# Folding the attention layer's query/key and value/output projections into two precomputed weight products

A Trainium2 kernel in Tile, reviewed for correctness before it was run.

## The reference

~~~python
import numpy as np
import jax
import jax.numpy as jnp
def _softmax(x, axis=-1):
    return jax.nn.softmax(x, axis=axis)
def _gelu(x):
    return jax.nn.gelu(x, approximate=True)
def _silu(x):
    return jax.nn.silu(x)
def _sigmoid(x):
    return jax.nn.sigmoid(x)
def _layernorm(x, axis=-1, eps=1e-5):
    m = jnp.mean(x, axis=axis, keepdims=True)
    v = jnp.var(x, axis=axis, keepdims=True)
    return (x - m) / jnp.sqrt(v + eps)
def _scatter_add(tgt, idx, src, axis=0):
    return tgt.at[idx].add(src)
def _segment_sum(src, seg, n):
    return jax.ops.segment_sum(src, seg, n)
kernel_name = 'mk_adj_preln_d4_adj_256_f066d0'
def setup_inputs(seed: int = 0):
    np.random.seed(seed)
    _w = jnp.asarray
    def _rec_inputs():
        import jax
        import jax.numpy as jnp
        _gk = jax.random.key(seed)
        x = -0.000125 + 0.9999 * jax.random.normal(jax.random.fold_in(_gk, 1), (128, 64, 256), jnp.float32)
        _a = jax.random.bernoulli(jax.random.fold_in(_gk, 2), 0.125, (64, 64))
        _a = jnp.logical_or(_a, jnp.swapaxes(_a, -1, -2))
        _a = jnp.logical_or(_a, jnp.eye(64, dtype=bool))
        _af = _a.astype(jnp.float32)
        _af = _af * jax.random.uniform(jax.random.fold_in(_gk, 3), (64, 64), jnp.float32, 0.05, 0.000488281)
        adj = _af
        return x, adj
    x, adj = _rec_inputs()
    def _L0_gnn_setup():
        import jax, jax.numpy as jnp
        import numpy as np
        B, T, D, H = (64, 2048, 256, 256)
        MAX_SKIP = 4
        def _lstm_last(Wih, Whh, bih, bhh, xs):
            N, _, Hd = xs.shape
            bias = bih + bhh
            def step(carry, x_t):
                h, c = carry
                g = x_t @ Wih.T + h @ Whh.T + bias
                i, f, gg, o = jnp.split(g, 4, axis=-1)
                c = jax.nn.sigmoid(f) * c + jax.nn.sigmoid(i) * jnp.tanh(gg)
                h = jax.nn.sigmoid(o) * jnp.tanh(c)
                return ((h, c), None)
            init = (jnp.zeros((N, Hd), xs.dtype), jnp.zeros((N, Hd), xs.dtype))
            (h_last, _), _ = jax.lax.scan(step, init, jnp.swapaxes(xs, 0, 1))
            return h_last
        key = jax.random.key(seed)
        ks = jax.random.split(key, 8)
        s = 0.05
        x = jax.random.normal(ks[0], (B, T, D), jnp.float32)
        adj = jax.random.uniform(ks[1], (T, T), jnp.float32) / T
        Wg0 = jax.random.normal(ks[2], (D, H), jnp.float32) * s
        bg0 = jnp.zeros((H,), jnp.float32)
        Wg1 = jax.random.normal(ks[3], (H, H), jnp.float32) * s
        bg1 = jnp.zeros((H,), jnp.float32)
        Wih = jax.random.normal(ks[4], (MAX_SKIP, 4 * H, H), jnp.float32) * s
        Whh = jax.random.normal(ks[5], (MAX_SKIP, 4 * H, H), jnp.float32) * s
        bih = jax.random.normal(ks[6], (MAX_SKIP, 4 * H), jnp.float32) * s
        bhh = jax.random.normal(ks[7], (MAX_SKIP, 4 * H), jnp.float32) * s
        return dict(x=x, adj=adj, Wg0=Wg0, bg0=bg0, Wg1=Wg1, bg1=bg1, Wih=Wih, Whh=Whh, bih=bih, bhh=bhh)
    _L0_gnn_all = _L0_gnn_setup()
    _L0_gnn_in = {k: v for k, v in _L0_gnn_all.items() if k in ('Wg0', 'bg0', 'Wg1', 'bg1', 'Wih', 'Whh', 'bih', 'bhh', )}
    del _L0_gnn_all
    def _L1_gnn_setup():
        import jax, jax.numpy as jnp
        import numpy as np
        EPS = 1e-05
        def _batchnorm(x, gamma, beta):
            mu = jnp.mean(x, axis=0)
            var = jnp.var(x, axis=0)
            return (x - mu) * jax.lax.rsqrt(var + EPS) * gamma + beta
        key = jax.random.key(seed)
        ks = jax.random.split(key, 4)
        b, n, d, h, o = (32, 2048, 256, 512, 256)
        features = jax.random.normal(ks[0], (b, n, d), dtype=jnp.float32)
        A = jax.random.uniform(ks[1], (n, n), dtype=jnp.float32)
        lim1 = float(np.sqrt(6.0 / (d + h)))
        W1 = jax.random.uniform(ks[2], (h, d), minval=-lim1, maxval=lim1, dtype=jnp.float32)
        b1 = jnp.zeros((h,), jnp.float32)
        lim2 = float(np.sqrt(6.0 / (h + o)))
        W2 = jax.random.uniform(ks[3], (o, h), minval=-lim2, maxval=lim2, dtype=jnp.float32)
        b2 = jnp.zeros((o,), jnp.float32)
        g1 = jnp.ones((h,), jnp.float32)
        be1 = jnp.zeros((h,), jnp.float32)
        g2 = jnp.ones((o,), jnp.float32)
        be2 = jnp.zeros((o,), jnp.float32)
        return {'features': features, 'A': A, 'W1': W1, 'b1': b1, 'g1': g1, 'be1': be1, 'W2': W2, 'b2': b2, 'g2': g2, 'be2': be2}
    _L1_gnn_all = _L1_gnn_setup()
    _L1_gnn_in = {k: v for k, v in _L1_gnn_all.items() if k in ('W1', 'b1', 'g1', 'be1', 'W2', 'b2', 'g2', 'be2', )}
    del _L1_gnn_all
    def _L2_gnn_setup():
        import jax, jax.numpy as jnp
        import numpy as np
        B, J, F_IN, F_OUT = (16384, 17, 256, 256)
        key = jax.random.key(seed)
        k1, k2, k3, k4 = jax.random.split(key, 4)
        gain = 1.414
        bound = gain * np.sqrt(6.0 / (F_IN + F_OUT))
        W = jax.random.uniform(k2, (3, F_IN, F_OUT), dtype=jnp.float32, minval=-bound, maxval=bound)
        stdv = 1.0 / np.sqrt(F_OUT)
        bias = jax.random.uniform(k4, (F_OUT,), dtype=jnp.float32, minval=-stdv, maxval=stdv)
        return {'x': jax.random.normal(k1, (B, J, F_IN), dtype=jnp.float32), 'W': W, 'adj': jax.random.uniform(k3, (J, J), dtype=jnp.float32), 'bias': bias}
    _L2_gnn_all = _L2_gnn_setup()
    _L2_gnn_in = {k: v for k, v in _L2_gnn_all.items() if k in ('W', 'bias', )}
    del _L2_gnn_all
    def _L3_gnn_setup():
        import jax, jax.numpy as jnp
        import numpy as np
        NEG = -1e+30
        key = jax.random.key(seed)
        ks = jax.random.split(key, 4)
        B, T, C = (4, 4096, 256)
        x = jax.random.normal(ks[0], (B, T, C), dtype=jnp.float32)
        adj_mask = jax.random.normal(ks[1], (T, T), dtype=jnp.float32)
        Wqkv = jax.random.normal(ks[2], (C, 3 * C), dtype=jnp.float32) * (1.0 / np.sqrt(C))
        Wo = jax.random.normal(ks[3], (C, C), dtype=jnp.float32) * (1.0 / np.sqrt(C))
        return {'x': x, 'adj_mask': adj_mask, 'Wqkv': Wqkv, 'Wo': Wo}
    _L3_gnn_all = _L3_gnn_setup()
    _L3_gnn_in = {k: v for k, v in _L3_gnn_all.items() if k in ('Wqkv', 'Wo', )}
    del _L3_gnn_all
    return {
        "x": x,
        "adj": adj,
        "L0_gnn_Wg0": _L0_gnn_in["Wg0"],
        "L0_gnn_bg0": _L0_gnn_in["bg0"],
        "L0_gnn_Wg1": _L0_gnn_in["Wg1"],
        "L0_gnn_bg1": _L0_gnn_in["bg1"],
        "L0_gnn_Wih": _L0_gnn_in["Wih"],
        "L0_gnn_Whh": _L0_gnn_in["Whh"],
        "L0_gnn_bih": _L0_gnn_in["bih"],
        "L0_gnn_bhh": _L0_gnn_in["bhh"],
        "L1_gnn_W1": _L1_gnn_in["W1"],
        "L1_gnn_b1": _L1_gnn_in["b1"],
        "L1_gnn_g1": _L1_gnn_in["g1"],
        "L1_gnn_be1": _L1_gnn_in["be1"],
        "L1_gnn_W2": _L1_gnn_in["W2"],
        "L1_gnn_b2": _L1_gnn_in["b2"],
        "L1_gnn_g2": _L1_gnn_in["g2"],
        "L1_gnn_be2": _L1_gnn_in["be2"],
        "L2_gnn_W": _L2_gnn_in["W"],
        "L2_gnn_bias": _L2_gnn_in["bias"],
        "L3_gnn_Wqkv": _L3_gnn_in["Wqkv"],
        "L3_gnn_Wo": _L3_gnn_in["Wo"],
    }
def reference(x, adj, L0_gnn_Wg0, L0_gnn_bg0, L0_gnn_Wg1, L0_gnn_bg1, L0_gnn_Wih, L0_gnn_Whh, L0_gnn_bih, L0_gnn_bhh, L1_gnn_W1, L1_gnn_b1, L1_gnn_g1, L1_gnn_be1, L1_gnn_W2, L1_gnn_b2, L1_gnn_g2, L1_gnn_be2, L2_gnn_W, L2_gnn_bias, L3_gnn_Wqkv, L3_gnn_Wo):
    import jax
    import jax.numpy as jnp
    def _L0_gnn_ref(x, adj, Wg0, bg0, Wg1, bg1, Wih, Whh, bih, bhh):
        import jax, jax.numpy as jnp
        import numpy as np
        B, T, D, H = (64, 2048, 256, 256)
        MAX_SKIP = 4
        def _lstm_last(Wih, Whh, bih, bhh, xs):
            N, _, Hd = xs.shape
            bias = bih + bhh
            def step(carry, x_t):
                h, c = carry
                g = x_t @ Wih.T + h @ Whh.T + bias
                i, f, gg, o = jnp.split(g, 4, axis=-1)
                c = jax.nn.sigmoid(f) * c + jax.nn.sigmoid(i) * jnp.tanh(gg)
                h = jax.nn.sigmoid(o) * jnp.tanh(c)
                return ((h, c), None)
            init = (jnp.zeros((N, Hd), xs.dtype), jnp.zeros((N, Hd), xs.dtype))
            (h_last, _), _ = jax.lax.scan(step, init, jnp.swapaxes(xs, 0, 1))
            return h_last
        h = jax.nn.relu(jnp.einsum('ts,bsh->bth', adj, x @ Wg0 + bg0))
        h = jax.nn.relu(jnp.einsum('ts,bsh->bth', adj, h @ Wg1 + bg1))
        Bv, Tv, Hd = h.shape
        for p in range(1, MAX_SKIP + 1):
            nw = Tv // p
            wins = h[:, :nw * p, :].reshape(Bv * nw, p, Hd)
            last = _lstm_last(Wih[p - 1], Whh[p - 1], bih[p - 1], bhh[p - 1], wins)
            idx = jnp.arange(nw) * p + (p - 1)
            h = h.at[:, idx, :].set(last.reshape(Bv, nw, Hd))
        return h
    def _L1_gnn_ref(features, A, W1, b1, g1, be1, W2, b2, g2, be2):
        import jax, jax.numpy as jnp
        import numpy as np
        EPS = 1e-05
        def _batchnorm(x, gamma, beta):
            mu = jnp.mean(x, axis=0)
            var = jnp.var(x, axis=0)
            return (x - mu) * jax.lax.rsqrt(var + EPS) * gamma + beta
        b, n, d = features.shape
        A_norm = A + jnp.eye(n, dtype=A.dtype)
        deg = jnp.sum(A_norm, axis=0) + jnp.sum(A_norm, axis=1) - jnp.diagonal(A_norm)
        dinv = jax.lax.rsqrt(deg)
        A_hat = A_norm * dinv[:, None] * dinv[None, :]
        agg = jnp.einsum('nm,bmd->bnd', A_hat, features)
        x = agg.reshape(-1, d)
        h = jax.nn.relu(_batchnorm(x @ W1.T + b1, g1, be1))
        out = h @ W2.T + b2
        out = _batchnorm(out, g2, be2)
        return out.reshape(b, n, -1)
    def _L2_gnn_ref(x, W, adj, bias):
        import jax, jax.numpy as jnp
        import numpy as np
        B, J, F_IN, F_OUT = (16384, 17, 256, 256)
        adj_0 = jnp.diag(jnp.diagonal(adj))
        adj_1 = jnp.triu(adj, k=1)
        adj_2 = jnp.tril(adj, k=-1)
        h = jnp.einsum('bjf,kfo->kbjo', x, W)
        out = jnp.einsum('ij,bjo->bio', adj_0, h[0]) + jnp.einsum('ij,bjo->bio', adj_1, h[1]) + jnp.einsum('ij,bjo->bio', adj_2, h[2])
        return out + bias[None, None, :]
    def _L3_gnn_ref(x, adj_mask, Wqkv, Wo):
        import jax, jax.numpy as jnp
        import numpy as np
        NEG = -1e+30
        B, T, C = x.shape
        qkv = x @ Wqkv
        q, k, v = jnp.split(qkv, 3, axis=-1)
        scale = 1.0 / jnp.sqrt(jnp.asarray(C, dtype=x.dtype))
        scores = jnp.einsum('btd,bsd->bts', q, k) * scale + adj_mask
        causal = jnp.tril(jnp.ones((T, T), dtype=bool))
        scores = jnp.where(causal, scores, NEG)
        attn = jax.nn.softmax(scores, axis=-1)
        y = jnp.einsum('bts,bsd->btd', attn, v)
        return y @ Wo
    h = jnp.maximum(_layernorm(x, axis=-1), 0.0)
    x = x + _L0_gnn_ref(h, adj, L0_gnn_Wg0, L0_gnn_bg0, L0_gnn_Wg1, L0_gnn_bg1, L0_gnn_Wih, L0_gnn_Whh, L0_gnn_bih, L0_gnn_bhh)
    h = jnp.maximum(_layernorm(x, axis=-1), 0.0)
    x = x + _L1_gnn_ref(h, adj, L1_gnn_W1, L1_gnn_b1, L1_gnn_g1, L1_gnn_be1, L1_gnn_W2, L1_gnn_b2, L1_gnn_g2, L1_gnn_be2)
    h = jnp.maximum(_layernorm(x, axis=-1), 0.0)
    x = x + _L2_gnn_ref(h, L2_gnn_W, adj, L2_gnn_bias)
    h = jnp.maximum(_layernorm(x, axis=-1), 0.0)
    x = x + _L3_gnn_ref(h, adj, L3_gnn_Wqkv, L3_gnn_Wo)
    return x
~~~

## The kernel before

This version passed the check below.

~~~python
from contextlib import ExitStack
import concourse.bass as bass
import concourse.tile as tile
from concourse import mybir
from concourse.bass import ts
from concourse.masks import make_identity
from concourse._compat import with_exitstack
F32 = mybir.dt.float32
AF = mybir.ActivationFunctionType
ALU = mybir.AluOpType
AX = mybir.AxisListType
P = 128
EPS = 1e-5
NEG = -1e30
@with_exitstack
def kernel_body(ctx: ExitStack, tc: tile.TileContext, a: dict, out: bass.AP):
    nc = tc.nc
    x = a["x"]
    B, T, D = x.shape
    NT = B * T
    KC = D // P
    SUP = 512
    NS = NT // SUP
    Q = SUP // P
    GRP = 2048
    NG = NT // GRP
    GB = GRP // T
    SG = GRP // SUP
    H1 = a["W1T"].shape[1]
    HC = H1 // P
    NL = a["WihT"].shape[0]
    G4 = a["WihT"].shape[2]
    NM = G4 // P
    assert T == 64 and D == 256 and NT % GRP == 0
    def rows(t):
        return t.rearrange("b t d -> (b t) d").rearrange("(s q p) d -> s p q d", p=P, q=Q)
    x_r, out_r = rows(x), rows(out)
    const = ctx.enter_context(tc.tile_pool(name="const", bufs=1))
    psum = ctx.enter_context(tc.tile_pool(name="psum", bufs=8, space=bass.MemoryType.PSUM))
    dram = ctx.enter_context(tc.tile_pool(name="dram", bufs=1, space=bass.MemoryType.DRAM))
    hpool = ctx.enter_context(tc.tile_pool(name="hpool", bufs=1))
    def bank():
        return psum.tile([P, 512], F32, tag="ps", name="ps")
    def load_const(name, src, shape):
        t = const.tile(shape, F32, tag=name, name=name)
        nc.scalar.dma_start(t, src)
        return t
    def row_bcast(name, src, n):
        t = const.tile([P, n], F32, tag=name, name=name)
        nc.scalar.dma_start(t, bass.AP(tensor=src.tensor, offset=src.offset, ap=[[0, P], [1, n]]))
        return t
    def weight(name, src):
        k, m = src.shape
        return load_const(name, src.rearrange("(c p) m -> p c m", p=P), [P, k // P, m])
    ident = const.tile([P, P], F32, tag="ident", name="ident")
    make_identity(nc, ident)
    ones = const.tile([P, P], F32, tag="ones", name="ones")
    nc.gpsimd.memset(ones, 1.0)
    mhalf = const.tile([P, 8], F32, tag="mhalf", name="mhalf")
    nc.gpsimd.memset(mhalf, -0.5)
    def block_diag(name, src):
        t = const.tile([P, P], F32, tag=name, name=name)
        nc.vector.memset(t, 0.0)
        for r in range(0, P, T):
            nc.scalar.dma_start(t[r : r + T, r : r + T], src)
        return t
    adj_bd = block_diag("adj_bd", a["adj"])
    adjT_bd = block_diag("adjT_bd", a["adjT"])
    wg0 = weight("wg0", a["Wg0"])
    bg0 = row_bcast("bg0", a["bg0"], D)
    wg1 = weight("wg1", a["Wg1"])
    bg1 = load_const("bg1", a["bg1"], [P, KC])
    bih = load_const("bih", a["bih"], [P, NL, NM])
    bhh = load_const("bhh", a["bhh"], [P, NL, NM])
    w1 = weight("w1", a["W1T"])
    w2 = weight("w2", a["W2T"])
    bn1 = load_const("bn1", a["bn1"], [P, 3, HC])
    bn2 = load_const("bn2", a["bn2"], [P, 3, KC])
    wl2 = [weight(f"wl2_{k}", a["W"][k]) for k in range(3)]
    bl2 = row_bcast("bl2", a["bias"], D)
    wqkv = weight("wqkv", a["Wqkv"])
    wo = weight("wo", a["Wo"])
    lbias = const.tile([P, NL, NM], F32, tag="lbias", name="lbias")
    nc.vector.tensor_add(lbias, bih, bhh)
    rs_col = const.tile([P, 1], F32, tag="rs_col", name="rs_col")
    nc.vector.reduce_sum(rs_col, adj_bd, axis=AX.X)
    rsb = const.tile([P, D], F32, tag="rsb", name="rsb")
    nc.vector.tensor_scalar_mul(rsb, bg0, rs_col)
    rs_row = const.tile([P, P], F32, tag="rs_row", name="rs_row")
    ps = bank()
    nc.tensor.matmul(ps[:, :P], ones, adjT_bd, start=True, stop=True)
    nc.vector.tensor_copy(rs_row, ps[:, :P])
    ahT = const.tile([P, P], F32, tag="ahT", name="ahT")
    scr = const.tile([P, P], F32, tag="scr", name="scr")
    deg = const.tile([P, 4], F32, tag="deg", name="deg")
    nc.vector.tensor_add(scr, adj_bd, ident)
    nc.vector.reduce_sum(deg[:, 0:1], scr, axis=AX.X)
    nc.vector.tensor_mul(scr, scr, ident)
    nc.vector.reduce_sum(deg[:, 1:2], scr, axis=AX.X)
    nc.vector.tensor_add(ahT, adjT_bd, ident)
    nc.vector.reduce_sum(deg[:, 2:3], ahT, axis=AX.X)
    nc.vector.tensor_add(deg[:, 0:1], deg[:, 0:1], deg[:, 2:3])
    nc.vector.tensor_sub(deg[:, 0:1], deg[:, 0:1], deg[:, 1:2])
    nc.gpsimd.tensor_tensor(deg[:, 3:4], deg[:, 0:1], mhalf[:, 0:1], ALU.pow)
    dd = const.tile([P, P], F32, tag="dd", name="dd")
    nc.vector.tensor_scalar_mul(dd, ident, deg[:, 3:4])
    ps = bank()
    nc.tensor.matmul(ps[:, :P], ones, dd, start=True, stop=True)
    nc.vector.scalar_tensor_tensor(ahT, ahT, deg[:, 3:4], ps[:, :P], op0=ALU.mult, op1=ALU.mult)
    adj3 = const.tile([P, 3, P], F32, tag="adj3", name="adj3")
    nc.vector.tensor_mul(adj3[:, 0, :], adjT_bd, ident)
    nc.gpsimd.affine_select(adj3[:, 1, :], adjT_bd, pattern=[[-1, P]], base=0, channel_multiplier=1,
                            compare_op=ALU.is_gt, fill=0.0)
    nc.gpsimd.affine_select(adj3[:, 2, :], adjT_bd, pattern=[[1, P]], base=0, channel_multiplier=-1,
                            compare_op=ALU.is_gt, fill=0.0)
    smask = const.tile([P, P], F32, tag="smask", name="smask")
    nc.gpsimd.affine_select(smask, adj_bd, pattern=[[-1, P]], base=0, channel_multiplier=1,
                            compare_op=ALU.is_ge, fill=NEG)
    nc.vector.memset(smask[T:P, 0:T], NEG)
    def bcast_q(t):
        return t[:, None, :].to_broadcast([P, Q, t.shape[1]])
    def layernorm_relu(pool, src):
        st = pool.tile([P, Q, 6], F32, tag="ln_st", name="ln_st")
        mv = pool.tile([P, Q, 2], F32, tag="ln_mv", name="ln_mv")
        rn = pool.tile([P, 2, Q], F32, tag="ln_rn", name="ln_rn")
        h = pool.tile([P, Q, D], F32, tag="ln_h", name="ln_h")
        for q in range(Q):
            nc.vector.bn_stats(st[:, q, :], src[:, q, :])
            nc.vector.bn_aggr(mv[:, q, :], st[:, q, :])
        nc.vector.tensor_scalar_add(rn[:, 0, :], mv[:, :, 1], EPS)
        nc.gpsimd.tensor_tensor(rn[:, 0, :], rn[:, 0, :], mhalf[:, :Q], ALU.pow)
        nc.vector.scalar_tensor_tensor(rn[:, 1, :], mv[:, :, 0], -1.0, rn[:, 0, :],
                                       op0=ALU.mult, op1=ALU.mult)
        for q in range(Q):
            nc.scalar.activation(h[:, q, :], src[:, q, :], AF.Relu,
                                 bias=rn[:, 1, q : q + 1], scale=rn[:, 0, q : q + 1])
        return h
    def aggregate(pool, h, mT, tag):
        g = pool.tile([P, KC, SUP], F32, tag=tag, name=tag)
        for c in range(KC):
            p_ = bank()
            for q in range(Q):
                nc.tensor.matmul(p_[:, ts(q, P)], h[:, q, ts(c, P)], mT, start=True, stop=True)
            nc.vector.tensor_copy(g[:, c, :], p_)
        return g
    def to_token_major(src, add, dst):
        for q2 in range(0, Q, 2):
            p_ = bank().rearrange("p (q d) -> p q d", q=2)
            for q in range(2):
                for c in range(KC):
                    nc.tensor.transpose(p_[:, q, ts(c, P)], src(c, q2 + q), ident)
            nc.vector.tensor_add(dst[:, q2 : q2 + 2, :], add[:, q2 : q2 + 2, :], p_)
    hT = [hpool.tile([P, KC, GRP], F32, tag=f"hT{g}", name=f"hT{g}") for g in range(NG)]
    def place(s):
        return hT[s // SG], (s % SG) * SUP
    with tc.tile_pool(name="pa", bufs=2) as pa, tc.tile_pool(name="pax", bufs=3) as pax:
        for s in range(NS):
            xt = pax.tile([P, Q, D], F32, tag="xt", name="xt")
            nc.sync.dma_start(xt, x_r[s])
            h = layernorm_relu(pa, xt)
            g0 = aggregate(pa, h, adjT_bd, "g0")
            h1 = pa.tile([P, Q, D], F32, tag="h1", name="h1")
            for q2 in range(0, Q, 2):
                p_ = bank().rearrange("p (q d) -> p q d", q=2)
                for q in range(2):
                    for c in range(KC):
                        nc.tensor.matmul(p_[:, q, :], g0[:, c, ts(q2 + q, P)], wg0[:, c, :],
                                         start=(c == 0), stop=(c == KC - 1))
                nc.vector.tensor_add(h1[:, q2 : q2 + 2, :], p_,
                                     rsb[:, None, :].to_broadcast([P, 2, D]))
            nc.scalar.activation(h1, h1, AF.Relu)
            g1 = aggregate(pa, h1, adjT_bd, "g1")
            dst, c0 = place(s)
            for o in range(KC):
                p_ = bank()
                for c in range(KC):
                    nc.tensor.matmul(p_, wg1[:, c, ts(o, P)], g1[:, c, :],
                                     start=(c == 0), stop=(c == KC - 1))
                t = pa.tile([P, SUP], F32, tag="h2", name="h2")
                nc.vector.scalar_tensor_tensor(
                    t.rearrange("p (q n) -> p q n", q=Q), bcast_q(rs_row), bg1[:, o : o + 1],
                    p_.rearrange("p (q n) -> p q n", q=Q), op0=ALU.mult, op1=ALU.add)
                nc.scalar.activation(dst[:, o, c0 : c0 + SUP], t, AF.Relu)
    with tc.tile_pool(name="lw", bufs=2) as lw, tc.tile_pool(name="lg", bufs=2) as lg, \
            tc.tile_pool(name="lh", bufs=3) as lh:
        for p in range(1, NL + 1):
            l = p - 1
            wih = lw.tile([P, KC, G4], F32, tag="wih", name="wih")
            nc.sync.dma_start(wih, a["WihT"][l].rearrange("(c p) m -> p c m", p=P))
            whh = None
            if p > 1:
                whh = lw.tile([P, KC, G4], F32, tag="whh", name="whh")
                nc.sync.dma_start(whh, a["WhhT"][l].rearrange("(c p) m -> p c m", p=P))
            nw = T // p
            nb = 1
            while 2 * nb * nw <= 512 and 2 * nb <= GB:
                nb *= 2
            N = nb * nw
            blocks = [(g, b) for g in range(NG) for b in range(0, GB, nb)]
            def cols(blk, c, j):
                g, b = blk
                v = hT[g][:, c, :].rearrange("p (b t) -> p b t", t=T)
                return v[:, b : b + nb, j : j + (nw - 1) * p + 1 : p]
            def step(blk, j, state):
                last = j == p - 1
                gate = {}
                for name, gi, fn in (("i", 0, AF.Sigmoid), ("g", 2, AF.Tanh),
                                     ("f", 1, AF.Sigmoid), ("o", 3, AF.Sigmoid)):
                    if name == "f" and j == 0:
                        continue
                    gt = lg.tile([P, KC, 512], F32, tag=f"g{name}", name=f"g{name}")
                    gate[name] = gt
                    for hc in range(KC):
                        m = gi * KC + hc
                        p_ = bank()
                        ops = [(wih, cols(blk, c, j), c) for c in range(KC)]
                        if j > 0:
                            ops += [(whh, state["h"][:, c, :N], c) for c in range(KC)]
                        for n, (w, r, c) in enumerate(ops):
                            o_ = p_[:, :N]
                            if n < KC:
                                o_ = o_.rearrange("p (b t) -> p b t", b=nb)
                            nc.tensor.matmul(o_, w[:, c, ts(m, P)], r,
                                             start=(n == 0), stop=(n == len(ops) - 1))
                        nc.scalar.activation(gt[:, hc, :N], p_[:, :N], fn,
                                             bias=lbias[:, l, m : m + 1])
                i_, g_, o_ = (gate[k][:, :, :N] for k in "igo")
                if j == 0:
                    cell = lg.tile([P, KC, 512], F32, tag="cell", name="cell")
                    state["c"] = cell
                    c_ = cell[:, :, :N]
                    nc.vector.tensor_mul(c_, i_, g_)
                else:
                    c_ = state["c"][:, :, :N]
                    nc.vector.tensor_mul(i_, i_, g_)
                    nc.vector.tensor_mul(c_, gate["f"][:, :, :N], c_)
                    nc.vector.tensor_add(c_, c_, i_)
                nc.scalar.activation(g_, c_, AF.Tanh)
                if not last:
                    hn = lh.tile([P, KC, 512], F32, tag="hn", name="hn")
                    nc.vector.tensor_mul(hn[:, :, :N], o_, g_)
                    state["h"] = hn
                else:
                    for c in range(KC):
                        nc.vector.tensor_mul(
                            cols(blk, c, j),
                            gate["o"][:, c, :N].rearrange("p (b t) -> p b t", b=nb),
                            gate["g"][:, c, :N].rearrange("p (b t) -> p b t", b=nb))
            for k in range(0, len(blocks), 2):
                pair = [(blk, {}) for blk in blocks[k : k + 2]]
                for j in range(p):
                    for blk, state in pair:
                        step(blk, j, state)
    x1d = [dram.tile([P, Q, D], F32, tag=f"x1d{s}", name=f"x1d{s}") for s in range(NS)]
    def bn_coeffs(pool, stats, nch, prm, name):
        mv = pool.tile([P, nch, 2], F32, tag=f"{name}mv", name=f"{name}mv")
        co = const.tile([P, 3, nch], F32, tag=f"{name}co", name=f"{name}co")
        for c in range(nch):
            nc.vector.bn_aggr(mv[:, c, :], stats[:, c, :, :].rearrange("p s k -> p (s k)"))
        nc.vector.tensor_scalar_add(co[:, 2, :], mv[:, :, 1], EPS)
        nc.gpsimd.tensor_tensor(co[:, 2, :], co[:, 2, :], mhalf[:, :nch], ALU.pow)
        nc.vector.tensor_mul(co[:, 0, :], co[:, 2, :], prm[:, 1, :])
        nc.vector.tensor_mul(co[:, 1, :], mv[:, :, 0], co[:, 0, :])
        nc.vector.tensor_sub(co[:, 1, :], prm[:, 2, :], co[:, 1, :])
        return co
    with tc.tile_pool(name="pz", bufs=1) as pz, tc.tile_pool(name="pb", bufs=2) as pb, \
            tc.tile_pool(name="pbx", bufs=3) as pbx:
        zb = [pz.tile([P, HC - KC, SUP], F32, tag=f"z{s}", name=f"z{s}") for s in range(NS)]
        st1 = pz.tile([P, HC, NS, 6], F32, tag="st1", name="st1")
        st2 = pz.tile([P, KC, NS, 6], F32, tag="st2", name="st2")
        def zslot(s, c):
            g, c0 = place(s)
            return g[:, c, c0 : c0 + SUP] if c < KC else zb[s][:, c - KC, :]
        for s in range(NS):
            g, c0 = place(s)
            xt = pbx.tile([P, Q, D], F32, tag="xt", name="xt")
            nc.sync.dma_start(xt, x_r[s])
            x1 = pbx.tile([P, Q, D], F32, tag="x1", name="x1")
            to_token_major(lambda c, q: g[:, c, c0 + q * P : c0 + (q + 1) * P], xt, x1)
            nc.sync.dma_start(x1d[s], x1)
            h = layernorm_relu(pb, x1)
            ag = aggregate(pb, h, ahT, "ag")
            for o in range(HC):
                p_ = bank()
                for c in range(KC):
                    nc.tensor.matmul(p_, w1[:, c, ts(o, P)], ag[:, c, :],
                                     start=(c == 0), stop=(c == KC - 1))
                z = zslot(s, o)
                nc.scalar.activation(z, p_, AF.Identity, bias=bn1[:, 0, o : o + 1])
                nc.vector.bn_stats(st1[:, o, s, :], z)
        co1 = bn_coeffs(pb, st1, HC, bn1, "bn1")
        for s in range(NS):
            for c in range(HC):
                z = zslot(s, c)
                nc.scalar.activation(z, z, AF.Relu, bias=co1[:, 1, c : c + 1],
                                     scale=co1[:, 0, c : c + 1])
            acc = []
            for o in range(KC):
                p_ = bank()
                acc.append(p_)
                for c in range(HC):
                    nc.tensor.matmul(p_, w2[:, c, ts(o, P)], zslot(s, c),
                                     start=(c == 0), stop=(c == HC - 1))
            for o in range(KC):
                y = zslot(s, o)
                nc.vector.tensor_scalar_add(y, acc[o], bn2[:, 0, o : o + 1])
                nc.vector.bn_stats(st2[:, o, s, :], y)
        co2 = bn_coeffs(pb, st2, KC, bn2, "bn2")
    with tc.tile_pool(name="pc", bufs=2) as pc, tc.tile_pool(name="pc1", bufs=1) as pc1:
        for s in range(NS):
            g, c0 = place(s)
            x1 = pc.tile([P, Q, D], F32, tag="x1", name="x1")
            nc.sync.dma_start(x1, x1d[s])
            y = g[:, :, c0 : c0 + SUP]
            for c in range(KC):
                nc.vector.tensor_scalar(y[:, c, :], y[:, c, :], co2[:, 0, c : c + 1],
                                        co2[:, 1, c : c + 1], op0=ALU.mult, op1=ALU.add)
            x2 = pc.tile([P, Q, D], F32, tag="x2", name="x2")
            to_token_major(lambda c, q: y[:, c, ts(q, P)], x1, x2)
            h = layernorm_relu(pc, x2)
            ag = pc1.tile([P, KC, 3, SUP], F32, tag="ag3", name="ag3", bufs=2)
            for q in range(Q):
                for c in range(KC):
                    p_ = bank()[:, : 3 * P]
                    nc.tensor.matmul(p_, h[:, q, ts(c, P)], adj3.rearrange("p k n -> p (k n)"),
                                     start=True, stop=True)
                    copy = nc.vector.tensor_copy if c else nc.scalar.copy
                    copy(ag[:, c, :, ts(q, P)], p_.rearrange("p (k n) -> p k n", k=3))
            x3 = pc.tile([P, Q, D], F32, tag="x3", name="x3")
            nc.gpsimd.tensor_add(x2, x2, bcast_q(bl2))
            for q2 in range(0, Q, 2):
                p_ = bank().rearrange("p (q d) -> p q d", q=2)
                for q in range(2):
                    for n in range(3 * KC):
                        c, k = divmod(n, 3)
                        nc.tensor.matmul(p_[:, q, :], ag[:, c, k, ts(q2 + q, P)], wl2[k][:, c, :],
                                         start=(n == 0), stop=(n == 3 * KC - 1))
                nc.vector.tensor_add(x3[:, q2 : q2 + 2, :], x2[:, q2 : q2 + 2, :], p_)
            h = layernorm_relu(pc, x3)
            h3T = pc.tile([P, KC, SUP], F32, tag="h3T", name="h3T")
            for c in range(KC):
                p_ = bank()
                for q in range(Q):
                    nc.tensor.transpose(p_[:, ts(q, P)], h[:, q, ts(c, P)], ident)
                nc.vector.tensor_copy(h3T[:, c, :], p_)
            qk = pc1.tile([P, 2 * KC, SUP], F32, tag="qk", name="qk")
            for o in range(2 * KC):
                p_ = bank()
                for c in range(KC):
                    nc.tensor.matmul(p_, wqkv[:, c, ts(o, P)], h3T[:, c, :],
                                     start=(c == 0), stop=(c == KC - 1))
                nc.scalar.copy(qk[:, o, :], p_)
            v = pc.tile([P, Q, D], F32, tag="v", name="v")
            for q2 in range(0, Q, 2):
                p_ = bank().rearrange("p (q d) -> p q d", q=2)
                for q in range(2):
                    for c in range(KC):
                        nc.tensor.matmul(p_[:, q, :], h3T[:, c, ts(q2 + q, P)],
                                         wqkv[:, c, 2 * D : 3 * D],
                                         start=(c == 0), stop=(c == KC - 1))
                nc.scalar.copy(v[:, q2 : q2 + 2, :], p_)
            p_ = bank()
            for q in range(Q):
                for c in range(KC):
                    nc.tensor.matmul(p_[:, ts(q, P)], qk[:, c, ts(q, P)], qk[:, KC + c, ts(q, P)],
                                     start=(c == 0), stop=(c == KC - 1))
            sc = pc.tile([P, Q, P], F32, tag="sc", name="sc")
            nc.vector.scalar_tensor_tensor(sc, p_.rearrange("p (q n) -> p q n", q=Q), D ** -0.5,
                                           bcast_q(smask), op0=ALU.mult, op1=ALU.add)
            mx = pc.tile([P, 3, Q], F32, tag="mx", name="mx")
            nc.vector.tensor_reduce(mx[:, 0, :], sc, AX.X, ALU.max, negate=True)
            for q in range(Q):
                nc.scalar.activation(sc[:, q, :], sc[:, q, :], AF.Exp, bias=mx[:, 0, q : q + 1],
                                     accum_out=mx[:, 1, q : q + 1])
            nc.vector.reciprocal(mx[:, 2, :], mx[:, 1, :])
            p_ = bank()
            for q in range(Q):
                nc.tensor.transpose(p_[:, ts(q, P)], sc[:, q, :], ident)
            eT = pc.tile([P, SUP], F32, tag="eT", name="eT")
            nc.vector.tensor_copy(eT, p_)
            yT = pc.tile([P, KC, SUP], F32, tag="yT", name="yT")
            for c in range(KC):
                p_ = bank()
                for q in range(Q):
                    nc.tensor.matmul(p_[:, ts(q, P)], v[:, q, ts(c, P)], eT[:, ts(q, P)],
                                     start=True, stop=True)
                nc.scalar.copy(yT[:, c, :], p_)
            for q2 in range(0, Q, 2):
                p_ = bank().rearrange("p (q d) -> p q d", q=2)
                for q in range(2):
                    for c in range(KC):
                        nc.tensor.matmul(p_[:, q, :], yT[:, c, ts(q2 + q, P)], wo[:, c, :],
                                         start=(c == 0), stop=(c == KC - 1))
                for q in range(2):
                    nc.vector.scalar_tensor_tensor(x3[:, q2 + q, :], p_[:, q, :],
                                                   mx[:, 2, q2 + q : q2 + q + 1],
                                                   x3[:, q2 + q, :], op0=ALU.mult, op1=ALU.add)
            nc.sync.dma_start(out_r[s], x3)
def kernel(x, adj, L0_gnn_Wg0, L0_gnn_bg0, L0_gnn_Wg1, L0_gnn_bg1, L0_gnn_Wih, L0_gnn_Whh,
           L0_gnn_bih, L0_gnn_bhh, L1_gnn_W1, L1_gnn_b1, L1_gnn_g1, L1_gnn_be1, L1_gnn_W2,
           L1_gnn_b2, L1_gnn_g2, L1_gnn_be2, L2_gnn_W, L2_gnn_bias, L3_gnn_Wqkv, L3_gnn_Wo):
    import numpy as np
    import concourse.bacc as bacc
    from concourse.bass_utils import run_bass_kernel_spmd as run
    def cols(v):
        v = np.asarray(v)
        v = v.reshape(*v.shape[:-1], -1, P)
        return np.moveaxis(v, -1, 0)
    laid = {
        "x": x, "adj": adj, "adjT": np.asarray(adj).T,
        "Wg0": L0_gnn_Wg0, "bg0": L0_gnn_bg0, "Wg1": L0_gnn_Wg1, "bg1": cols(L0_gnn_bg1),
        "WihT": np.asarray(L0_gnn_Wih).transpose(0, 2, 1),
        "WhhT": np.asarray(L0_gnn_Whh).transpose(0, 2, 1),
        "bih": cols(L0_gnn_bih), "bhh": cols(L0_gnn_bhh),
        "W1T": np.asarray(L1_gnn_W1).T, "W2T": np.asarray(L1_gnn_W2).T,
        "bn1": cols(np.stack([L1_gnn_b1, L1_gnn_g1, L1_gnn_be1])),
        "bn2": cols(np.stack([L1_gnn_b2, L1_gnn_g2, L1_gnn_be2])),
        "W": L2_gnn_W, "bias": L2_gnn_bias, "Wqkv": L3_gnn_Wqkv, "Wo": L3_gnn_Wo,
    }
    nc = bacc.Bacc("TRN2", target_bir_lowering=False, num_devices=1)
    arrays, aps = {}, {}
    for name, v in laid.items():
        v = np.ascontiguousarray(v)
        arrays[f"in_{name}_dram"] = v
        aps[name] = nc.dram_tensor(f"in_{name}_dram", v.shape, mybir.dt.from_np(v.dtype),
                                   kind="ExternalInput").ap()
    out = nc.dram_tensor("out_dram", x.shape, F32, kind="ExternalOutput").ap()
    with tile.TileContext(nc) as tc:
        kernel_body(tc, aps, out)
    r = run(nc, [arrays], core_ids=[0])
    return r.results[0]["out_dram"]
~~~

## The change

The causal attention layer has no bias on its projections, so its scores equal h (Wq Wkᵀ) hᵀ and its output equals softmax(scores) h (Wv Wo). The change computes the two 256×256 products once on the TensorEngine, between the graph aggregation phase and the LSTM phase, in a short-lived pool. The per-tile loop then needs one projection instead of separate query, key and value projections, and uses the normalised activations directly as keys and values. This removes matmuls and PSUM evacuations from every one of the 16 tiles and frees SBUF.

~~~diff
--- before.py
+++ after.py
@@ -77,10 +77,10 @@
     bn1 = load_const("bn1", a["bn1"], [P, 3, HC])
     bn2 = load_const("bn2", a["bn2"], [P, 3, KC])
     wl2 = [weight(f"wl2_{k}", a["W"][k]) for k in range(3)]
     bl2 = row_bcast("bl2", a["bias"], D)
-    wqkv = weight("wqkv", a["Wqkv"])
-    wo = weight("wo", a["Wo"])
+    wqk = const.tile([P, KC, D], F32, tag="wqk", name="wqk")
+    wvo = const.tile([P, KC, D], F32, tag="wvo", name="wvo")
     lbias = const.tile([P, NL, NM], F32, tag="lbias", name="lbias")
     nc.vector.tensor_add(lbias, bih, bhh)
     rs_col = const.tile([P, 1], F32, tag="rs_col", name="rs_col")
     nc.vector.reduce_sum(rs_col, adj_bd, axis=AX.X)
@@ -180,8 +180,27 @@
                 nc.vector.scalar_tensor_tensor(
                     t.rearrange("p (q n) -> p q n", q=Q), bcast_q(rs_row), bg1[:, o : o + 1],
                     p_.rearrange("p (q n) -> p q n", q=Q), op0=ALU.mult, op1=ALU.add)
                 nc.scalar.activation(dst[:, o, c0 : c0 + SUP], t, AF.Relu)
+    with tc.tile_pool(name="wt", bufs=1) as wt:
+        wqkv = wt.tile([P, KC, 3 * D], F32, tag="wqkv", name="wqkv")
+        nc.scalar.dma_start(wqkv, a["Wqkv"].rearrange("(c p) m -> p c m", p=P))
+        wo = wt.tile([P, KC, D], F32, tag="wo", name="wo")
+        nc.scalar.dma_start(wo, a["Wo"].rearrange("(c p) m -> p c m", p=P))
+        wT = wt.tile([P, 3 * KC, D], F32, tag="wT", name="wT")
+        for k in range(3):
+            p_ = bank().rearrange("p (d c) -> p d c", d=KC)
+            for d in range(KC):
+                for c in range(KC):
+                    nc.tensor.transpose(p_[:, d, ts(c, P)], wqkv[:, c, ts(k * KC + d, P)], ident)
+            nc.vector.tensor_copy(wT[:, k * KC : (k + 1) * KC, :], p_)
+        for left, right, to in ((0, wT[:, KC : 2 * KC, :], wqk), (2, wo, wvo)):
+            p_ = bank().rearrange("p (c m) -> p c m", c=KC)
+            for c in range(KC):
+                for d in range(KC):
+                    nc.tensor.matmul(p_[:, c, :], wT[:, left * KC + d, ts(c, P)], right[:, d, :],
+                                     start=(d == 0), stop=(d == KC - 1))
+            nc.vector.tensor_copy(to, p_)
     with tc.tile_pool(name="lw", bufs=2) as lw, tc.tile_pool(name="lg", bufs=2) as lg, \
             tc.tile_pool(name="lh", bufs=3) as lh:
         for p in range(1, NL + 1):
             l = p - 1
@@ -342,28 +361,19 @@
                 p_ = bank()
                 for q in range(Q):
                     nc.tensor.transpose(p_[:, ts(q, P)], h[:, q, ts(c, P)], ident)
                 nc.vector.tensor_copy(h3T[:, c, :], p_)
-            qk = pc1.tile([P, 2 * KC, SUP], F32, tag="qk", name="qk")
-            for o in range(2 * KC):
-                p_ = bank()
-                for c in range(KC):
-                    nc.tensor.matmul(p_, wqkv[:, c, ts(o, P)], h3T[:, c, :],
+            qk = pc1.tile([P, KC, SUP], F32, tag="qk", name="qk")
+            for o in range(KC):
+                p_ = bank()
+                for c in range(KC):
+                    nc.tensor.matmul(p_, wqk[:, c, ts(o, P)], h3T[:, c, :],
                                      start=(c == 0), stop=(c == KC - 1))
                 nc.scalar.copy(qk[:, o, :], p_)
-            v = pc.tile([P, Q, D], F32, tag="v", name="v")
-            for q2 in range(0, Q, 2):
-                p_ = bank().rearrange("p (q d) -> p q d", q=2)
-                for q in range(2):
-                    for c in range(KC):
-                        nc.tensor.matmul(p_[:, q, :], h3T[:, c, ts(q2 + q, P)],
-                                         wqkv[:, c, 2 * D : 3 * D],
-                                         start=(c == 0), stop=(c == KC - 1))
-                nc.scalar.copy(v[:, q2 : q2 + 2, :], p_)
             p_ = bank()
             for q in range(Q):
                 for c in range(KC):
-                    nc.tensor.matmul(p_[:, ts(q, P)], qk[:, c, ts(q, P)], qk[:, KC + c, ts(q, P)],
+                    nc.tensor.matmul(p_[:, ts(q, P)], qk[:, c, ts(q, P)], h3T[:, c, ts(q, P)],
                                      start=(c == 0), stop=(c == KC - 1))
             sc = pc.tile([P, Q, P], F32, tag="sc", name="sc")
             nc.vector.scalar_tensor_tensor(sc, p_.rearrange("p (q n) -> p q n", q=Q), D ** -0.5,
                                            bcast_q(smask), op0=ALU.mult, op1=ALU.add)
@@ -381,16 +391,16 @@
             yT = pc.tile([P, KC, SUP], F32, tag="yT", name="yT")
             for c in range(KC):
                 p_ = bank()
                 for q in range(Q):
-                    nc.tensor.matmul(p_[:, ts(q, P)], v[:, q, ts(c, P)], eT[:, ts(q, P)],
+                    nc.tensor.matmul(p_[:, ts(q, P)], h[:, q, ts(c, P)], eT[:, ts(q, P)],
                                      start=True, stop=True)
                 nc.scalar.copy(yT[:, c, :], p_)
             for q2 in range(0, Q, 2):
                 p_ = bank().rearrange("p (q d) -> p q d", q=2)
                 for q in range(2):
                     for c in range(KC):
-                        nc.tensor.matmul(p_[:, q, :], yT[:, c, ts(q2 + q, P)], wo[:, c, :],
+                        nc.tensor.matmul(p_[:, q, :], yT[:, c, ts(q2 + q, P)], wvo[:, c, :],
                                          start=(c == 0), stop=(c == KC - 1))
                 for q in range(2):
                     nc.vector.scalar_tensor_tensor(x3[:, q2 + q, :], p_[:, q, :],
                                                    mx[:, 2, q2 + q : q2 + q + 1],
~~~

## The check

The check is the build for the chip, then a run in the instruction-level simulator with its race detector on. The run must end, and the outputs must be finite and agree with the reference within bounds. The ways it can end:

A. it passes
B. a data race: two accesses to the same memory (SBUF, PSUM or DRAM) that nothing orders, a PSUM bank conflict among them
C. a semaphore race: a wait that different increments can meet, or an increment or clear that is not ordered with a wait and can change what the wait sees
D. deadlock or hang: instructions wait on each other for ever, whether the build finds the cycle, the simulator stops, or the run times out
E. NaN or inf turns up in an output or on the way
F. wrong values: finite, but they differ from the reference by more than the check allows
G. a read of memory that was never written or still holds another tile's data, or an access out of bounds
H. the build refuses the kernel: no space, an operand or instruction that the hardware rules do not allow, or a check of the builder such as low-precision accumulation
I. the chip stops the program with an error

## The review, before the run

Sizes: D=256, KC=2, P=128, SUP=512, Q=4, NS=16.

**Index algebra of the fold (riskiest).**
- `wqkv[p, c, m]` holds Wqkv[cP+p, m]. The transpose into `p_[:, d, ts(c, P)]` reads `wqkv[:, c, ts(k * KC + d, P)]`, so `wT[j, k*KC+d, cP+i]` = W_k[cP+i, dP+j]. The last column block is 5, columns 640 to 767, which is in bounds.
- For `left=0`, lhsT[j,i] = Wq[cP+i, dP+j] and rhs[j,m] = Wk[m, dP+j]. Summing over j and d gives (Wq Wkᵀ)[cP+i, m], stored in `wqk[:, c, :]`.
- For `left=2`, slots 4 and 5 hold Wvᵀ and `wo[:, d, :]` holds Wo rows dP+j. The result is Wv Wo.

**Use in the loop.**
- `qk` becomes (h·wqk)ᵀ. The score matmul takes `qk[:, c, ts(q, P)]` as lhsT and `h3T[:, c, ts(q, P)]` as rhs, so out[t,s] = Σ (h·wqk)[t,m] h[s,m]. Query stays on the rows, as `smask` and the row maximum expect. A swapped product would have transposed the scores, but the orientation is right.
- `h[:, q, ts(c, P)]` against `eT` gives Σ_s h[s,f] e[t,s], already in the `yT` layout. `wvo` then replaces `wo`.
- The factor `mx[:, 2, …]` is per token and commutes with the right-hand product. `D ** -0.5` is still applied once.

**Lifetime of `h`.** The second `ln_h` of each trip is now read until the `yT` matmuls. The tag has two slots and each trip makes two tiles. The first is dead after the `adj3` matmuls, so trip s+1's first tile can use that slot. Its second tile waits at most for trip s's `yT`, which depends on nothing from s+1. There is no cycle. The name `h` is not rebound between `h3T` and `yT`, and nothing writes that tile in place.

**PSUM.**
- Each new tile is 2×256 fp32, exactly one 2 KiB bank.
- In the product loop `c` is outer and `d` inner. Group c=0 is complete before c=1's `start` clears the bank's written-bits; the data stays.
- The existing `p_[:, q, :]` loops use the same pattern. The transposes do not accumulate.
- Five banks are taken one after another, each drained by a VectorE copy, out of eight slots.

**SBUF.**
- `const` loses 6 KiB + 2 KiB and gains 2 KiB + 2 KiB.
- `wt` needs 6 + 2 + 6 = 14 KiB per partition, between `pa`/`pax` (about 48 KiB) and the LSTM pools (about 84 KiB), so it sets no new peak.
- Phase C drops `v` and halves `qk`.
- A first write into `const` after other pools have opened is already done by `bn_coeffs`.

**Ordering and deadlock.**
- The two `nc.scalar.dma_start` loads may wait for released `pa` space. Every releaser is earlier work.
- `wih` and `whh` may wait for `wt` space, whose last readers are the product matmuls. The waits run one way.
- `wqk` and `wvo` are written once and read only in phase C. Tile sees the write and the reads on the same tiles and orders them.
- `qk` with one buffer waits for the previous trip's score matmuls, as before.

**Operands.** All operands are fp32. Shapes match: `to` is [P, 2, 256] and `p_` is [P, 2, 256]. `right[:, d, :]` slices an AP, which the kernel already does with `y[:, c, :]`. No use of `v`, or of `wqkv` and `wo` outside the `wt` block, remains.

**Uninitialised reads.** All of `wT`, `wqk`, `wvo`, `qk` and the four 128-column score blocks are written in full before use.

**Numerics.** Entries of Wq Wkᵀ are about 1/16. Reassociating in fp32 moves scores by rounding only, and the row maximum is still subtracted before `Exp`.

Least trust goes to the `left * KC + d` indexing and the longer life of `h`. Both close under the trace above.

Chances: A 95%, B 0.5%, C 0.3%, D 1%, E 0.4%, F 1.3%, G 0.5%, H 0.8%, I 0.2%.

Forecast: A

## The result

The version passed the check. It also gave the right result on a Trainium2 chip.

## Which parts matter

Each of these was run through the same check:

- the change without its part at lines 184 to 184 (from `with tc.tile_pool(name="lw", bufs=2) as lw, tc.tile_pool(name="lg", bu`) of the kernel before: was refused by the build ("  line 419, in kernel: with tile.TileContext(nc) as tc:")
- the change without its part at lines 346 to 361 (from `qk = pc1.tile([P, 2 * KC, SUP], F32, tag="qk", name="qk")`) of the kernel before: deadlocked ("DeadlockException: Deadlock detected! /   line 447, in kernel: with tile.TileContext(nc) as tc:")

## Why

**The algebra.** The reference layer has no bias on `Wqkv` or `Wo`. The scores therefore depend on Wq and Wk only through Wq Wkᵀ, and the output depends on Wv and Wo only through Wv Wo.

The transposes give `wT` slots 0–1 for Wqᵀ, 2–3 for Wkᵀ and 4–5 for Wvᵀ. The tuple `((0, wT[:, KC : 2 * KC, :], wqk), (2, wo, wvo))` then forms both products, and `left * KC + d` selects slots 0–1 and 4–5. In the loop, `qk` is the left operand and `h3T` the right, so queries stay on the rows, where `smask` and the row maximum expect them. Exchanging the first pair would give Wk Wqᵀ and transposed scores: finite but wrong values (not run).

**Weights written before they are read.** With the insertion at line 184 left out, the loop still reads `wqk` and `wvo`, but nothing writes them. The build refused that version. The printed line is only the `with tile.TileContext(nc) as tc:` frame, so the cause is inferred: a tile gets its slot at its first write, and these two tiles have none.

**Lifetime of the raw weights.** In the whole change, every read of `wqkv` and `wo` lies inside the `wt` block, so their release depends only on work before the LSTM. The run with lines 346 to 361 left out breaks this. It keeps the old projection code, which reads `wqkv[:, c, ts(o, P)]` and `wqkv[:, c, 2 * D : 3 * D]` in the last phase. The frame numbers agree: 447 − 419 = 28, which is the 19 inserted lines plus the 9 by which the old block is longer than the new one.

In code order, the holder comes first: `wqkv` in `wt`. The LSTM pools come next, opened after `wt` closes. The late readers of `wqkv` come last. The likely cycle is as follows:
- A tile of a later pool, most simply an LSTM weight tile, waits for the space of `wqkv`.
- The release of `wqkv` waits for the last-phase matmuls.
- Those matmuls need `h3T`, which descends from the LSTM's result in `hT`.

The result was `DeadlockException: Deadlock detected!`. The message names no tile, so which tile waits is not settled. The old loop was safe because `weight("wqkv", a["Wqkv"])` put the tile in `const`, which stays open throughout.

**The accumulation groups.** Two groups share the bank in `p_[:, c, :]`. The loop keeps `c` outside and `d` inside, so the c=0 sum is finished before `start=(d == 0)` of c=1. The Trainium skill's "PSUM — Partial Sum Buffer" states that the first matmul of a group clears the written-bits of the whole bank in the quadrants it touches, but not the data. With `d` outside, the d=1 matmul of c=0 would overwrite its partial sum (not run).

**The longer life of `h`.** `yT` now reads `h[:, q, ts(c, P)]`. Each trip makes two `ln_h` tiles in two slots. The next trip's first tile can take the slot of this trip's first, and its second waits at most for this trip's `yT` matmuls. Those need nothing from the next trip. With one slot for the tag, the next trip's first `ln_h` would have to wait for this trip's `yT` matmuls; no such version was run.

**Not settled.** No speed figure is shown, nor the size of the rounding difference from reassociating the products, only that it stays within the check's bounds.

## On a chip

The result states that the version also gave the right output on a Trainium2 chip, so correctness there is not left to inference for that run. No timing is shown, so whether the fold is faster on the chip stays open.

## The review in hindsight

The forecast was right. Two steps carried it. The index algebra closed the chance of wrong values by writing out `wT[j, k*KC+d, cP+i]` and the orientation of the scores.

The checks of remaining readers and of the order of waits answered the risk of deadlock from the short-lived pool: "No use of `v`, or of `wqkv` and `wo` outside the `wt` block, remains", together with "The waits run one way." The run that kept the old projections shows what the first of these was worth, since a read of `wqkv` outside that block did deadlock.

One phrase is coarser than the code, though right for the pool as a whole. The review says of the `wt` space that its "last readers are the product matmuls". That holds for `wo` and `wT`, but `wqkv` is last read by the transposes. The conclusion is unaffected.

Least trust went to the indexing and to `h`, while the shorter life of the raw weights, where a run shows that leftover reads deadlock, was treated in a few sentences. The review was correct there but did not say what a leftover reader would do.

## What to carry to other kernels

When a change moves a tile from a pool that lives for the whole kernel into a short-lived one, search every later phase for a remaining reader. One late read can hold the space that the work before it needs, and here such a version deadlocked at build. When precomputed tiles replace loaded ones, confirm that the code filling them is present, since the version without it was refused by the build. When two accumulation groups share a PSUM bank and quadrant and each begins with a `start`, finish one before the other starts, because the start clears the written-bits of the whole bank in its quadrants.
